# A change to a kernel

A Trainium2 kernel in Tile. Each change is traced through the code before it is run; then its result is given, and at the end why.

## The inputs

From the reference program:

~~~python
kernel_name = 'mk_perceiver_d4_seqx_r4_c9b012'
~~~

The reference program's inputs, by name, type and shape:

~~~text
x: float32 [32, 32, 256]
ctx_768: float32 [32, 257, 192]
L0_xattn_Wq: float32 [256, 256]
L0_xattn_bq: float32 [256]
L0_xattn_Wk: float32 [192, 256]
L0_xattn_bk: float32 [256]
L0_xattn_Wv: float32 [192, 256]
L0_xattn_bv: float32 [256]
L0_xattn_Wo: float32 [256, 256]
L0_xattn_bo: float32 [256]
L0_attn_Wq: float32 [256, 256]
L0_attn_Wk: float32 [256, 256]
L0_attn_Wv: float32 [256, 256]
L0_attn_Wo: float32 [256, 256]
L0_attn_Wqp: float32 [256, 256]
L0_attn_Wkp: float32 [256, 256]
L0_attn_lambda_raw: float32 [16]
L0_ffn_gate_w: float32 [256, 8]
L0_ffn_gate_b: float32 [8]
L0_ffn_w1: float32 [8, 256, 1024]
L0_ffn_b1: float32 [8, 1024]
L0_ffn_w2: float32 [8, 1024, 256]
L0_ffn_b2: float32 [8, 256]
L1_xattn_Wq: float32 [256, 256]
L1_xattn_bq: float32 [256]
L1_xattn_Wk: float32 [192, 256]
L1_xattn_bk: float32 [256]
L1_xattn_Wv: float32 [192, 256]
L1_xattn_bv: float32 [256]
L1_xattn_Wo: float32 [256, 256]
L1_xattn_bo: float32 [256]
L1_attn_w_qkv: float32 [256, 768]
L1_attn_w_out: float32 [256, 256]
L1_attn_b_out: float32 [256]
L1_attn_gamma: float32 [256]
L1_attn_beta: float32 [256]
L1_ffn_gate: float32 [256, 16]
L1_ffn_W1: float32 [16, 256, 512]
L1_ffn_b1: float32 [16, 512]
L1_ffn_W2: float32 [16, 512, 256]
L1_ffn_b2: float32 [16, 256]
L2_xattn_Wq: float32 [256, 512]
L2_xattn_Wk: float32 [192, 512]
L2_xattn_Wv: float32 [192, 512]
L2_xattn_Wo: float32 [512, 256]
L2_xattn_bo: float32 [256]
L2_attn_attention_mask: int32 [4, 512]
L2_attn_ln_attn_g: float32 [256]
L2_attn_ln_attn_b: float32 [256]
L2_attn_Wq: float32 [256, 256]
L2_attn_bq: float32 [256]
L2_attn_Wk: float32 [256, 256]
L2_attn_bk: float32 [256]
L2_attn_Wv: float32 [256, 256]
L2_attn_bv: float32 [256]
L2_attn_ln_conv_g: float32 [256]
L2_attn_ln_conv_b: float32 [256]
L2_attn_conv_w: float32 [256, 64, 4]
L2_attn_conv_b: float32 [256]
L2_attn_ln_boom_g: float32 [256]
L2_attn_ln_boom_b: float32 [256]
L2_attn_Wb: float32 [1024, 256]
L2_attn_bb: float32 [1024]
L2_attn_Wu: float32 [256, 1024]
L2_attn_bu: float32 [256]
L2_ffn_Wr: float32 [256, 8]
L2_ffn_br: float32 [8]
L2_ffn_W1: float32 [8, 256, 256]
L2_ffn_b1: float32 [8, 256]
L2_ffn_W2: float32 [8, 256, 256]
L2_ffn_b2: float32 [8, 256]
L3_xattn_Wq: float32 [256, 256]
L3_xattn_bq: float32 [256]
L3_xattn_Wk: float32 [192, 256]
L3_xattn_bk: float32 [256]
L3_xattn_Wv: float32 [192, 256]
L3_xattn_bv: float32 [256]
L3_attn_Wq: float32 [256, 16, 16]
L3_attn_Wk: float32 [256, 16, 16]
L3_attn_Wv: float32 [256, 16, 16]
L3_attn_Wout: float32 [16, 16, 256]
L3_ffn_qw: float32 [256, 256]
L3_ffn_qb: float32 [256]
L3_ffn_kw: float32 [256, 64]
L3_ffn_kb: float32 [64]
L3_ffn_vw: float32 [256, 64]
L3_ffn_vb: float32 [64]
L3_ffn_ow: float32 [256, 256]
L3_ffn_ob: float32 [256]
L3_ffn_gate_w: float32 [256, 8]
L3_ffn_w1: float32 [8, 256, 512]
L3_ffn_w2: float32 [8, 512, 256]
L3_ffn_norm1_w: float32 [256]
L3_ffn_norm2_w: float32 [256]
~~~

## The kernel

This version passes the check below. Parts that the changes do not touch are left out, as marked.

~~~python
from contextlib import ExitStack
import concourse.bass as bass
import concourse.tile as tile
from concourse import mybir
from concourse.masks import make_identity
from concourse._compat import with_exitstack
F32 = mybir.dt.float32
U32 = mybir.dt.uint32
I32 = mybir.dt.int32
AF = mybir.ActivationFunctionType
ALU = mybir.AluOpType
AX = mybir.AxisListType
PSUM = bass.MemoryType.PSUM
P = 128
B, S, D = 32, 32, 256
NT = B * S // P
NH = 2
HT = NT // NH
DC = 192
LK = 257
# ... lines 21 to 32 left out
def _offsets(sizes):
    at, out = 0, {}
# ... lines 35 to 40 left out
class Kernel:
# ... lines 42 to 49 left out
        self.small = pool("small", bufs=4)
# ... lines 51 to 53 left out
        self.xg = self.t(dram, [MOST_ROWS, D], "xg")
        self.yg = self.t(dram, [MOST_ROWS, D], "yg")
    def t(self, pool, shape, tag, bufs=None):
        self.n += 1
        kw = {} if bufs is None else {"bufs": bufs}
        return pool.tile(list(shape), F32, tag=tag, name=f"{tag}_{self.n}", **kw)
    def tu(self, pool, shape, tag, bufs=None):
        self.n += 1
        return pool.tile(list(shape), U32, tag=tag, name=f"{tag}_{self.n}", bufs=bufs)
    def mm_ps(self):
        return self.t(self.ps_m, [P, 512], "mm")
    def sc_ps(self):
        return self.t(self.ps_s, [P, 2, 512], "sc")
    def tp_ps(self):
        return self.mm_ps()
    def mm(self, out, lhsT, rhs, start=True, stop=True):
        self.nc.tensor.matmul(out, lhsT, rhs, start=start, stop=stop)
    def copy(self, out, in_):
        self.flip ^= 1
        if self.flip:
            self.nc.vector.tensor_copy(out, in_)
        else:
            self.nc.scalar.copy(out, in_)
    def col(self, name, i):
        s = COL_AT[name].start + i
        return self.cols[:, s : s + 1]
    def cst(self, name):
        return self.consts[:, CONST_AT[name]]
# ... lines 82 to 99 left out
    def rsqrt(self, var, n, eps, scale=1.0):
# ... lines 101 to 106 left out
        for _ in range(3):
# ... lines 108 to 113 left out
        self.ident = self.t(self.const, [P, P], "ident")
        make_identity(nc, self.ident)
        self.ones = self.t(self.const, [P, P], "ones")
# ... lines 117 to 126 left out
        self.parity = self.t(self.const, [P, 2], "parity")
# ... lines 128 to 132 left out
        one = self.t(self.small, [P, S], "one32", 1)
# ... lines 134 to 138 left out
    def clear_places(self):
        z = self.t(self.act, [P, D], "h", 4)
        self.nc.gpsimd.memset(z, 0.0)
        for i in range(MOST_ROWS // (8 * P)):
            self.nc.sync.dma_start(self.xg[i * 8 * P : (i + 1) * 8 * P, :].rearrange("(p j) d -> p j d", j=8), z.unsqueeze(1).to_broadcast([P, 8, D]))
    def load_ctx(self):
        nc, a = self.nc, self.a
        self.ctxA = self.t(self.const, [P, B * LK], "ctxA")
        self.ctxB = self.t(self.const, [P, B // 2 * LK], "ctxB")
        self.lastA = self.t(self.const, [P, B], "lastA")
        self.lastB = self.t(self.const, [P, B // 2], "lastB")
        self.lastZ = self.t(self.const, [P, B], "lastZ")
        nc.gpsimd.memset(self.lastZ, 0.0)
        self.lastB64 = self.t(self.const, [64, B], "lastB64")
        n = 4 * LK
        for g in range(8):
            s = slice(g * n, (g + 1) * n)
            nc.scalar.dma_start(self.ctxA[:, s], a["ctxT"][0:P, s])
            rest = a["ctxT"][P:DC, s].rearrange("p (i o k) -> p o i k", o=2, k=LK)
            for odd in range(2):
                nc.scalar.dma_start(
                    self.ctxB[64 * odd : 64 * odd + 64, g * 2 * LK : (g + 1) * 2 * LK].rearrange("p (i k) -> p i k", k=LK), rest[:, odd]
                )
            for ctx, last, m in ((self.ctxA, self.lastA, 4), (self.ctxB, self.lastB, 2)):
                v = ctx.rearrange("p (b k) -> p b k", k=LK)[:, g * m : (g + 1) * m, :]
                by = last[:, g * m : (g + 1) * m]
                nc.vector.tensor_copy(by.unsqueeze(2), v[:, :, LK - 1 : LK])
                nc.vector.tensor_tensor(v, v, by.unsqueeze(2).to_broadcast([P, m, LK]), ALU.subtract)
            for odd in range(2):
                r = slice(64 * odd, 64 * odd + 64)
                nc.vector.tensor_copy(
                    self.lastZ[r, 4 * g : 4 * g + 4].rearrange("p (i o) -> p o i", o=2)[:, odd], self.lastB[r, 2 * g : 2 * g + 2]
                )
        for odd in range(2):
            nc.sync.dma_start(self.lastB64.rearrange("p (i o) -> p o i", o=2)[:, odd], self.lastB[64 * odd : 64 * odd + 64, :])
    def of_last(self, out, w, b0, b1, bias):
        for f in range(2):
            fs = slice(f * P, (f + 1) * P)
            ps = self.mm_ps()
            self.mm(ps[:, 0 : b1 - b0], w[:, 0, fs], self.lastA[:, b0:b1], True, False)
            self.mm(ps[:, 0 : b1 - b0], w[:, 1, fs], self.lastZ[:, b0:b1], False, True)
            self.nc.scalar.activation(out[:, f, b0:b1], ps[:, 0 : b1 - b0], AF.Identity, bias=self.col(bias, f))
    def transpose_tile(self, src, dst, c0, gb=None):
        nc = self.nc
        tp = self.tp_ps()
        for c in range(2):
            nc.tensor.transpose(tp[:, c * P : (c + 1) * P], src[:, c * P : (c + 1) * P], self.ident)
        if gb is None:
            self.copy(dst[:, :, c0 : c0 + P], tp[:, 0:256].rearrange("p (c t) -> p c t", c=2))
        else:
            for c in range(2):
                nc.vector.tensor_scalar(
                    dst[:, c, c0 : c0 + P], tp[:, c * P : (c + 1) * P], self.col(gb[0], c), self.col(gb[1], c), ALU.mult, ALU.add
                )
    def norm(self, src, dst=None):
        nc = self.nc
        mv = self.t(self.small, [P, HT, 2], "mv")
        for i in range(HT):
            st = self.t(self.small, [P, 6], "st")
            nc.vector.bn_stats(st, src[i])
            nc.vector.bn_aggr(mv[:, i, :], st)
        rstd = self.rsqrt(mv[:, :, 1], HT, EPS)
        out = []
        for i in range(HT):
            h = dst[i] if dst else self.t(self.act, [P, D], "h", 4)
            nc.vector.tensor_scalar(h, src[i], mv[:, i, 0:1], rstd[:, i : i + 1], ALU.subtract, ALU.mult)
            out.append(h)
        return out
    def norm_T(self, src, dst=None, gb=None):
        halves = []
        for hf in range(NH):
            hT = self.t(self.act, [P, 2, 512], "hT", 3)
            s = slice(hf * HT, (hf + 1) * HT)
            for i, h in enumerate(self.norm(src[s], dst[s] if dst else None)):
                self.transpose_tile(h, hT, i * P, gb)
            halves.append(hT)
        return halves
    def project_T(self, dst, hT, w, nc_out, bias=None, func=AF.Identity):
        for f in range(nc_out):
            ps = self.mm_ps()
            for c in range(2):
                self.mm(ps, w[:, c, f * P : (f + 1) * P], hT[:, c, :], c == 0, c == 1)
            if bias is None and func is AF.Identity:
                self.copy(dst[:, f, :], ps)
            elif bias is None:
                self.nc.scalar.activation(dst[:, f, :], ps, func)
            else:
                self.nc.scalar.activation(dst[:, f, :], ps, func, bias=self.col(bias, f))
    def project_out(self, aT, w, n_in):
        ps = self.mm_ps()
        for c in range(n_in):
            self.mm(ps[:, 0:D], aT(c), w[:, c, :], c == 0, c == n_in - 1)
        return ps[:, 0:D]
    def add_row(self, row):
        for i in range(NT):
            self.nc.gpsimd.tensor_tensor(self.x[i], self.x[i], row, ALU.add)
    def softmax_row(self, src, p, g, scale, mx, sm):
        self.nc.scalar.activation(p[:, g, :], src, AF.Exp, bias=mx[:, g : g + 1], scale=scale, accum_out=sm[:, g : g + 1])
    def xattn_heads(self, L, clip=None):
        nc, a, tc = self.nc, self.a, self.tc
        scale = 0.25
        pre = f"L{L}_xattn_"
        wq = self.load_w(a[pre + "Wq"])
        wk, wv = self.load_wc(a[pre + "Wk"]), self.load_wc(a[pre + "Wv"])
# ... lines 243 to 376 stand in the diff
        vmean = self.t(pool, [P, 2, B], "vmean", 1)
        def clip(n, src, junk, most, mx):
            nc.vector.tensor_scalar(junk, src, float("inf"), 0.0, ALU.is_le, ALU.add, accum_out=count[:, n : n + 1])
            held = self.t(pool, [P, 2, LK], "held", 2)
            for g in range(2):
                nc.vector.tensor_scalar(held[:, g, :], src[:, g, :], most, -most, ALU.min, ALU.max, accum_out=mx[:, g : g + 1])
            return held
        def end(hf, aT):
            if hf == 0:
                meanA = self.t(pool, [P, B], "meanA", 1)
                nc.vector.tensor_reduce(meanA, self.ctxA.rearrange("p (b k) -> p b k", k=LK), AX.X, ALU.add)
                meanB = self.t(pool, [P, B // 2], "meanB", 1)
                nc.vector.tensor_reduce(meanB, self.ctxB.rearrange("p (b k) -> p b k", k=LK), AX.X, ALU.add)
                for f in range(2):
                    fs = slice(f * P, (f + 1) * P)
                    ps = self.sc_ps()
                    for odd in range(2):
                        r = slice(odd * 64, odd * 64 + 64)
# ... lines 395 to 403 stand in the diff
                self.mm(ps[:, 0:1], self.ones, row)
                nc.vector.tensor_scalar(bad, ps[:, 0:1], float(B * 16 * S * LK) - 0.5, None, ALU.is_lt)
            for f in range(2):
                nc.vector.copy_predicated(
                    aT[:, f, :].rearrange("p (b q) -> p b q", q=S),
                    bad.bitcast(U32).unsqueeze(2).to_broadcast([P, 16, S]),
                    vmean[:, f, hf * 16 : hf * 16 + 16].unsqueeze(2).to_broadcast([P, 16, S]),
                )
        return {"clip": clip, "end": end}
    def turned(self, pool, wk, nf, tag):
        w = self.t(pool, [P, nf, DC], tag, 1)
        for f in range(nf):
            fs = slice(f * P, (f + 1) * P)
            tp = self.tp_ps()
            self.nc.tensor.transpose(tp[:, 0:P], wk[:, 0, fs], self.ident)
            self.nc.tensor.transpose(tp[:, P:DC], wk[0:64, 1, fs], self.ident[0:64, 0:64])
            self.copy(w[:, f, :], tp[:, 0:DC])
        return w
    def keys_rows(self, pool, i, bufs=2):
        nc = self.nc
        rows = self.t(pool, [P, 2, 2, DC], "rows", bufs)
        tp = self.tp_ps()
        for o in range(2):
            for j in range(2):
                k0 = (2 * i + o) * LK + j * P
                nc.tensor.transpose(tp[:, (2 * o + j) * P : (2 * o + j + 1) * P], self.ctxA[:, k0 : k0 + P], self.ident)
        self.copy(rows[:, :, :, 0:P], tp.rearrange("p (o j d) -> p o j d", o=2, j=2))
        tp = self.tp_ps()
        for j in range(2):
            k0 = i * LK + j * P
            nc.tensor.transpose(tp[:, j * P : (j + 1) * P], self.ctxB[:, k0 : k0 + P], self.ident)
        self.copy(rows[:, :, :, P:DC], tp[:, 0:256].rearrange("p (j o d) -> p o j d", j=2, o=2))
        return rows
    def shifted(self, out, in_, by):
        self.flip ^= 1
        if self.flip:
            self.nc.vector.tensor_scalar(out, in_, by, None, ALU.add)
        else:
            self.nc.scalar.activation(out, in_, AF.Identity, bias=by)
    def xattn_turned(self):
        nc, a, tc = self.nc, self.a, self.tc
        pre = "L2_xattn_"
        scale = 64 ** -0.5
        NQ, BQ, TQ = 4, 8, 256
        bo = self.load_row(pre + "bo")
        with ExitStack() as st:
            pool = self.big = st.enter_context(tc.tile_pool(name="xa2", bufs=2))
            wq = self.load_w(a[pre + "Wq"], "e1", 2)
            wk = self.load_wc(a[pre + "Wk"], "e1", 2)
            wv = self.load_wc(a[pre + "Wv"], "e2", 2)
            wo = self.load_w(a[pre + "Wo"], "e2", 2)
            wkT = self.turned(pool, wk, 4, "wkT")
            hT = self.norm_T(self.x)
            self.add_row(bo)
            def queries(n):
                q = self.t(pool, [P, 4, TQ], "q", 1)
                ts = slice(n % 2 * TQ, n % 2 * TQ + TQ)
                for f in range(4):
                    if f % 2 == 0:
                        ps = self.mm_ps()
                    for c in range(2):
                        self.mm(ps[:, f % 2 * TQ : f % 2 * TQ + TQ], wq[:, c, f * P : (f + 1) * P], hT[n // 2][:, c, ts], c == 0, c == 1)
                    if f % 2 == 1:
                        self.copy(q[:, f - 1 : f + 1, :], ps.rearrange("p (f t) -> p f t", f=2))
                uA = self.t(pool, [P, BQ, 8, S], "uA", 2)
                uB = self.t(pool, [P, BQ // 2, 8, S], "uB", 2)
                for f in range(4):
                    ps = self.sc_ps()
                    heads = [slice(64 * e, 64 * e + 64) for e in range(2)]
                    for e, es in enumerate(heads):
                        self.mm(ps[:, e, 0:TQ], wkT[es, f, 0:P], q[es, f, :])
                    for o in range(2):
                        for e, es in enumerate(heads):
                            qs = q[es, f, :].rearrange("p (i o s) -> p o i s", o=2, s=S)[:, o]
                            self.mm(ps[64 * o : 64 * o + 64, e, TQ : TQ + P], wkT[es, f, P:DC], qs)
                    hs = slice(2 * f, 2 * f + 2)
                    self.copy(uA[:, :, hs, :].rearrange("p b e s -> p e b s"), ps[:, :, 0:TQ].rearrange("p e (b s) -> p e b s", s=S))
                    self.copy(uB[:, :, hs, :].rearrange("p b e s -> p e b s"), ps[:, :, TQ : TQ + P].rearrange("p e (b s) -> p e b s", s=S))
                return uA, uB
            def front(n, i, uA, uB):
                b0 = n * BQ + 2 * i
                scs = [self.sc_ps(), self.sc_ps()]
                for g in range(2):
                    gs = slice(4 * g, 4 * g + 4)
                    for o, sc in enumerate(scs):
                        self.mm(sc[:, g, 0:LK], uA[:, 2 * i + o, gs, :], self.ctxA[:, (b0 + o) * LK : (b0 + o + 1) * LK], True, False)
                    for o, sc in enumerate(scs):
                        r = slice(64 * o, 64 * o + 64)
                        self.mm(sc[:, g, 0:LK], uB[r, i, gs, :], self.ctxB[r, b0 // 2 * LK : (b0 // 2 + 1) * LK], False, True)
                out = []
                for sc in scs:
                    p = self.t(pool, [P, 2, LK], "p", 4)
                    mx = self.t(self.small, [P, 2], "mx")
                    sm = self.t(self.small, [P, 2], "sm")
                    nc.vector.reduce_max(mx, sc[:, :, 0:LK], axis=AX.X)
                    nc.vector.tensor_scalar(mx, mx, -scale, None, ALU.mult)
                    for g in range(2):
                        self.softmax_row(sc[:, g, 0:LK], p, g, scale, mx, sm)
                    nc.vector.reciprocal(sm, sm)
                    for g in range(2):
                        nc.vector.tensor_scalar(p[:, g, 0:256], p[:, g, 0:256], sm[:, g : g + 1], None, ALU.mult)
                    out.append(p)
                return out
            def back(n, i, uA, uB, ps_):
                b0 = n * BQ + 2 * i
                rows = self.keys_rows(pool, b0 // 2)
                pTs = []
                for p in ps_:
                    tp = self.tp_ps()
# ... lines 513 to 515 left out
                    pT = self.t(pool, [P, 2, 256], "pT", 2)
# ... lines 517 to 526 left out
                flat = lambda v: v.rearrange("p h s -> p (h s)")
# ... lines 528 to 530 left out
            def values(n, uA, uB):
                ps = self.sc_ps()
                for f in range(4):
                    for o in range(2):
                        r = slice(64 * o, 64 * o + 64)
                        for e in range(2):
                            h = 2 * f + e
                            out = ps[64 * e : 64 * e + 64, o, f * P : (f + 1) * P]
                            self.mm(out, wv[:, 0, h * 64 : h * 64 + 64], uA.rearrange("p (i o) h s -> p o i h s", o=2)[:, o, :, h, :], True, False)
                    for o in range(2):
                        r = slice(64 * o, 64 * o + 64)
                        for e in range(2):
                            h = 2 * f + e
                            out = ps[64 * e : 64 * e + 64, o, f * P : (f + 1) * P]
                            self.mm(out, wv[r, 1, h * 64 : h * 64 + 64], uB[r, :, h, :], False, True)
                oT = self.t(pool, [P, 4, TQ], "oT", 1)
                for o in range(2):
                    self.copy(
                        oT.rearrange("p f (i o s) -> p o f i s", o=2, s=S)[:, o], ps[:, o, :].rearrange("p (f i s) -> p f i s", f=4, s=S)
                    )
                for t in range(2):
                    self.onto_x(2 * n + t, self.project_out(lambda c: oT[:, c, t * P : (t + 1) * P], wo, 4))
            before = None
            for n in range(NQ):
                u = queries(n)
                for i in range(BQ // 2):
# ... lines 557 to 561 left out
                    before = (n, i, *u, p)
            back(*before)
            values(NQ - 1, *before[2:4])
    def xattn_one(self):
        nc, a, tc = self.nc, self.a, self.tc
        pre = "L3_xattn_"
        wq, wk, wv = self.load_w(a[pre + "Wq"]), self.load_wc(a[pre + "Wk"]), self.load_wc(a[pre + "Wv"])
        bv = self.load_row(pre + "bv")
        scale = D ** -0.5
        every = lambda v, o: v.rearrange("p (i o) -> p o i", o=2)[:, o]
        with ExitStack() as st:
            pool = st.enter_context(tc.tile_pool(name="xa3", bufs=2))
            wkT = self.turned(pool, wk, 2, "wkT")
            kb = self.t(pool, [P, 2, B], "kb", 1)
            for f in range(2):
                fs = slice(f * P, (f + 1) * P)
# ... lines 578 to 612 left out
            last = self.t(pool, [P, NT], "last", 1)
            nc.vector.tensor_copy(last, lastS[:, 0:NT])
            def front(i):
                sc = self.sc_ps()
                for k in range(2):
                    for b4 in range(4):
                        b = 4 * i + b4
                        u, ctx, c = ((uA, self.ctxA, b), (uB, self.ctxB, b // 2))[k]
                        self.mm(sc[b4 * S : b4 * S + S, 0, 0:LK], u[:, b * S : b * S + S], ctx[:, c * LK : (c + 1) * LK], k == 0, k == 1)
                rows = [self.keys_rows(pool, 2 * i + k, 4) for k in range(2)]
                p = self.t(pool, [P, 1, LK], "p", 2)
                mx = self.t(self.small, [P, 2], "mx")
                sm = self.t(self.small, [P, 2], "sm")
                s = last[:, i : i + 1]
                nc.vector.reduce_max(mx[:, 0:1], sc[:, 0, 0:LK], axis=AX.X)
                nc.vector.tensor_scalar(mx[:, 0:1], mx[:, 0:1], s, -scale, ALU.add, ALU.mult)
                nc.vector.scalar_tensor_tensor(mx[:, 0:1], s, scale, mx[:, 0:1], ALU.mult, ALU.add)
                self.softmax_row(sc[:, 0, 0:LK], p, 0, scale, mx, sm)
                nc.vector.reciprocal(sm[:, 0:1], sm[:, 0:1])
                return p, sm, rows
            def back(i, p, sm, rows):
                tp = self.tp_ps()
                for j in range(2):
                    nc.tensor.transpose(tp[:, j * P : (j + 1) * P], p[:, 0, j * P : (j + 1) * P], self.ident)
                pT = self.t(pool, [P, 2, P], "pT", 2)
# ... lines 638 to 645 left out
                tp = self.tp_ps()
# ... lines 647 to 660 left out
            before = None
            for i in range(NT):
# ... lines 663 to 665 left out
                before = got
            back(NT - 1, *before)
    def parted(self, dst, f, ps, bias=None, bias1=None):
        nc = self.nc
        src = ps.rearrange("p (b s) -> p b s", s=S)
        if bias is None:
            nc.vector.tensor_scalar(dst[:, f, :, 0, :], src, self.parity[:, 0:1], None, ALU.mult)
            nc.scalar.activation(dst[:, f, :, 1, :], src, AF.Copy, scale=self.parity[:, 1:2])
        else:
            nc.vector.tensor_scalar(dst[:, f, :, 0, :], src, bias, self.parity[:, 0:1], ALU.add, ALU.mult)
            nc.scalar.activation(dst[:, f, :, 1, :], src, AF.Identity, bias=bias1, scale=self.parity[:, 1:2])
    def attention(self, pool, wv, bv, wo, soften, causal, end):
        nc = self.nc
        quarter = [slice(32 * r, 32 * r + 32) for r in range(4)]
        def front(hf, i, parts, hT):
            ts = slice(i * P, (i + 1) * P)
            scs = [self.sc_ps(), self.sc_ps()]
# ... lines 683 to 704 left out
            pT = self.t(pool, [P, 512], "spT", 2)
            nc.vector.transpose(pT, p.rearrange("p h k -> p (h k)"))
            return hf * HT + i, v, pT
        def back(t, v, pT):
            scs = [self.sc_ps(), self.sc_ps()]
            for f in range(2):
                for r, rs in enumerate(quarter):
                    for b, bs in enumerate(quarter):
                        at = (2 * r + f) * 64
                        out = scs[b // 2][rs, b % 2, 0:P].rearrange("p (e f s) -> p f e s", e=2, f=2)[:, f]
                        self.mm(out, v[bs, f * P + 32 * r : f * P + 32 * r + 32], pT[bs, at : at + 64])
            oT = self.t(pool, [P, 2, P], "soT", 2)
            odd = self.parity[:, 1:2].bitcast(U32).unsqueeze(2).unsqueeze(3).to_broadcast([P, 2, 2, S])
            for k, sc in enumerate(scs):
                src = sc[:, :, 0:P].rearrange("p b (e f s) -> p e b f s", e=2, f=2)
                dst = oT.rearrange("p f (b s) -> p b f s", s=S)[:, 2 * k : 2 * k + 2]
                nc.scalar.copy(dst, src[:, 0])
                nc.vector.copy_predicated(dst, odd, src[:, 1])
            end(t, self.project_out(lambda c: oT[:, c, :], wo, 2))
        before = []
# ... lines 725 to 759 left out
    def l0_attn(self):
        nc, a, tc = self.nc, self.a, self.tc
        w = {n: self.load_w(a["L0_attn_" + n]) for n in ("Wq", "Wqp", "Wk", "Wkp", "Wv", "Wo")}
        hT = self.norm_T(self.x)
# ... lines 764 to 768 left out
        with ExitStack() as st:
            pool = st.enter_context(tc.tile_pool(name="sa0", bufs=1))
            W = [P, 2, 2, 512]
            def phases(hf):
                t = self.t(pool, W, "t", 1)
                th = self.t(pool, W, "th", 1)
                kt, kc, ks = (self.t(pool, [P, 2, 16, 2, S], n, 1) for n in ("kt", "kc", "ks"))
                qc, qs = (self.t(pool, [P, 2, 512], n, 1) for n in ("qc", "qs"))
                for n, (wt, wp) in enumerate((("Wq", "Wqp"), ("Wk", "Wkp"))):
                    for f in range(2):
                        fs = slice(f * P, (f + 1) * P)
# ... lines 780 to 875 left out
    def gates(self, hT, w, E, row=None):
        nc = self.nc
        lg = self.t(self.small, [P, NT, E], "lg", 1)
        for hf in range(NH):
# ... lines 880 to 892 left out
        W = [P, NT, E, E]
        other = lg.unsqueeze(2).to_broadcast(W)
        own = lg.unsqueeze(3).to_broadcast(W)
# ... lines 896 to 902 left out
        before = self.t(self.small, [P, NT, E], "top_n", 1)
        nc.vector.reduce_sum(before, gt, axis=AX.X)
        m = self.t(self.small, [P, NT, E], "top_m", 1)
        nc.vector.tensor_scalar(m, before, k - 0.5, None, ALU.is_lt)
        self.before = before
# ... lines 908 to 910 left out
        W = [P, NT, E]
        r = self.t(self.small, [P, NT], "wo_r", 1)
        nc.vector.reduce_max(r, lg, axis=AX.X)
# ... lines 914 to 921 left out
        nc.vector.reduce_sum(r, e, axis=AX.X)
# ... lines 923 to 927 left out
    def moe(self, pool, hT, E, H, w1, w2, b1, func, comb, acc, b2=None):
# ... lines 929 to 948 left out
        before = None
# ... lines 950 to 967 left out
        W = [P, NT, E]
        flat = lambda v: v.rearrange("p t e -> p (t e)")
        ps = self.mm_ps()
# ... lines 971 to 973 left out
        sums = self.t(self.small, [P, NT + 1, E], "sums", 1)
# ... lines 975 to 980 left out
    def places(self, pool, rank, comb, E, K, cap):
        nc = self.nc
        W, WK = [P, NT, E], [P, NT, K, E]
        seq = self.seq
        eid = seq[:, 0:E].unsqueeze(1).to_broadcast(W)
        held = self.t(pool, W, "pl_held", 1)
        nc.vector.tensor_scalar(held, rank, cap - 1.0, None, ALU.min)
        at = self.t(pool, W, "pl_at", 1)
# ... lines 989 to 999 left out
        for name, src in (("to", full), ("of", at), ("by", kept)):
# ... lines 1001 to 1010 left out
    def moe_rows(self, pool, h, E, H, K, cap, w1, w2, b1, func, m, comb, acc, b2=None):
# ... lines 1012 to 1014 left out
        to, of, by = self.places(pool, rank, comb, E, K, cap)
        rows = E * cap
# ... lines 1017 to 1058 left out
        before = None
# ... lines 1060 to 1108 left out
        nc.vector.reduce_max(top, total, axis=AX.X)
        flag = self.tu(self.small, [P, 1], "flag", 1)
        nc.vector.tensor_scalar(flag, top, cap + 0.5, None, ALU.is_gt)
        more = nc.values_load(flag[0:1, 0:1], min_val=0, max_val=1, skip_runtime_bounds_check_because="a comparison's result")
# ... lines 1113 to 1162 left out
        pre = "L2_attn_"
        wq, wk, wv = (self.load_w(a[pre + n]) for n in ("Wq", "Wk", "Wv"))
        rows = {n: self.load_row(pre + n) for n in ("conv_b", "bq", "bk", "bv", "bu")}
# ... lines 1166 to 1246 left out
        pre = "L3_ffn_"
        vb, ob, n1, n2 = (self.load_row(pre + n) for n in ("vb", "ob", "norm1_w", "norm2_w"))
# ... lines 1249 to 1294 left out
    k.xattn_heads(1, clip=1e4)
# ... lines 1296 to 1309 left out
    same = p[:, None] // S == p[None, :] // S
# ... lines 1311 to 1357 left out
~~~

## The check

Each version is built for the chip and then run in the instruction-level simulator with its race detector on. The run must end, and the outputs must be finite and agree with the reference within bounds. A version can fail by a data race, a semaphore race, a deadlock, NaN or inf, wrong values, a read of memory that it has not written, or a refusal by the build. The simulator fills memory that was never written with NaN and refuses most reads of bytes that still belong to an earlier tile. Tile gives a tile its slot at its first write; tiles of one tag take their slots in the order in which the code first writes them, while other ready work may be reordered; a deadlock over slots is found when the kernel is built. The race detector takes semaphore waits and drains, with what follows from them, as order. Queue order serves between TensorE's matmuls and transposes, except in the row-tile case below; on another engine it does not order a compute instruction's write after an earlier compute instruction's read, whatever the distance. It also counts as data races, when nothing orders them, two engines on one PSUM bank and 32-partition quadrant, reads included; two matmuls from different row tiles of one tiling mode into one bank and quadrant; and two Pool instructions in which different Q7 cores both read or both write the same 16 partitions, the cores being counted from each operand's start partition. A wait on an engine's compute instruction covers its earlier compute instructions. Most reads of SBUF or PSUM bytes last written under another tensor's name are refused, padding included.

## Change 1, to the kernel above

~~~diff
--- before.py
+++ after.py
@@ -243,134 +243,272 @@
         wo = self.load_w(a[pre + "Wo"])
         bo = self.load_row(pre + "bo")
         with ExitStack() as st:
-            pool = st.enter_context(tc.tile_pool(name=f"xa{L}", bufs=2))
+            outer = st.enter_context(tc.tile_pool(name=f"xo{L}", bufs=2))
             hT = self.norm_T(self.x)
             self.add_row(bo)
-            bq = self.t(pool, [P, 2, 2], "bq", 1)
+            aT = [self.t(outer, [P, 2, 512], "aT", 2) for _ in range(NH)]
+            bq = self.t(outer, [P, 2, 2], "bq", 1)
             at = COL_AT[pre + "bq"]
             nc.vector.tensor_tensor(
                 bq, self.cols[:, at].unsqueeze(2).to_broadcast([P, 2, 2]), self.parity.unsqueeze(1).to_broadcast([P, 2, 2]), ALU.mult
             )
-            qx, aT = [], []
-            for hf in range(NH):
-                q = self.t(pool, [P, 2, 16, 2, S], "qx", 2)
-                for f in range(2):
-                    ps = self.mm_ps()
-                    for c in range(2):
-                        self.mm(ps, wq[:, c, f * P : (f + 1) * P], hT[hf][:, c, :], c == 0, c == 1)
-                    self.parted(q, f, ps, self.col(pre + "bq", f), bq[:, f, 1:2])
-                qx.append(q)
-                aT.append(self.t(pool, [P, 2, 512], "aT", 2))
-            kb = self.t(pool, [P, 2, B], "kb", 1)
+            kb = self.t(outer, [P, 2, B], "kb", 1)
+            vb = self.t(outer, [P, 2, B], "vb", 1)
             self.of_last(kb, wk, 0, 8, pre + "bk")
-            vb = self.t(pool, [P, 2, B], "vb", 1)
-            guard = self.nan_guard(vb, wv, pool) if clip else None
-            def keys_values(i):
-                bs = (2 * i, 2 * i + 1)
-                rows = (slice(0, 64), slice(64, P))
-                kts = [self.t(pool, [P, 2, LK], "kt", 4) for _ in bs]
-                vs = [self.t(pool, [P, 2, D], "v", 4) for _ in bs]
-                for f in range(2):
-                    fs = slice(f * P, (f + 1) * P)
-                    pss = [self.mm_ps() for _ in bs]
-                    for b, ps in zip(bs, pss):
-                        self.mm(ps[:, 0:LK], wk[:, 0, fs], self.ctxA[:, b * LK : (b + 1) * LK], True, False)
-                    for r, ps in zip(rows, pss):
-                        self.mm(ps[:, 0:LK], wk[r, 1, fs], self.ctxB[r, i * LK : (i + 1) * LK], False, True)
-                    for b, ps, kt in zip(bs, pss, kts):
-                        nc.scalar.activation(kt[:, f, :], ps[:, 0:LK], AF.Identity, bias=kb[:, f, b : b + 1])
-                pss = [self.mm_ps() for _ in bs]
-                for j in range(2):
-                    for b, ps in zip(bs, pss):
-                        k0 = b * LK + j * P
-                        self.mm(ps[:, j * D : (j + 1) * D], self.ctxA[:, k0 : k0 + P], wv[:, 0, :], True, False)
-                    for r, ps in zip(rows, pss):
-                        k0 = i * LK + j * P
-                        self.mm(ps[:, j * D : (j + 1) * D], self.ctxB[r, k0 : k0 + P], wv[r, 1, :], False, True)
-                for ps, v in zip(pss, vs):
-                    self.copy(v, ps.rearrange("p (j d) -> p j d", j=2))
-                return kts, vs
-            def front(b, kt):
-                q = qx[b // 16]
-                out = []
-                scs = [self.sc_ps(), self.sc_ps()]
-                for f in range(2):
-                    for r in range(4):
-                        rs = slice(32 * r, 32 * r + 32)
-                        self.mm(scs[r // 2][64 * f : 64 * f + 64, r % 2, 0:LK], q[rs, f, b % 16, :, :], kt[rs, f, :])
-                for k, sc in enumerate(scs):
-                    p = self.t(pool, [P, 2, LK], "p", 4)
-                    mx = self.t(self.small, [P, 2], "mx")
-                    sm = self.t(self.small, [P, 2], "sm")
-                    src = sc[:, :, 0:LK]
-                    if clip:
-                        src = guard["clip"](2 * b + k, src, p, clip / scale, mx)
-                    else:
-                        nc.vector.reduce_max(mx, src, axis=AX.X)
-                    nc.vector.tensor_scalar(mx, mx, -scale, None, ALU.mult)
-                    for g in range(2):
-                        self.softmax_row(src[:, g, :], p, g, scale, mx, sm)
-                    nc.vector.reciprocal(sm, sm)
-                    nc.vector.tensor_scalar(p[:, 0, 0:256], p[:, 0, 0:256], sm[:, 0:1], None, ALU.mult)
-                    nc.gpsimd.tensor_tensor(p[:, 1, 0:256], p[:, 1, 0:256], sm[:, 1:2].to_broadcast([P, 256]), ALU.mult)
-                    out.append(p)
-                return out
-            def back(b, ps_, v, o):
-                pT = self.t(pool, [P, 2, 4, P], "pT", 2)
-                for j in range(2):
-                    tp = self.tp_ps()
-                    for r in range(4):
-                        nc.tensor.transpose(tp[:, r * P : (r + 1) * P], ps_[r // 2][:, r % 2, j * P : (j + 1) * P], self.ident)
-                    self.copy(pT[:, j], tp.rearrange("p (r t) -> p r t", r=4))
-                for f in range(2):
-                    for j in range(2):
-                        for r in range(4):
-                            rs = slice(32 * r, 32 * r + 32)
-                            out = o[rs, (b % 2 * 2 + f) * 64 : (b % 2 * 2 + f + 1) * 64]
-                            self.mm(out, v[:, j, f * P + 32 * r : f * P + 32 * r + 32], pT[:, j, r, f * 64 : f * 64 + 64], j == 0, j == 1)
-            def own(i, o):
-                src = o[:, 0:256].rearrange("p (b f e s) -> p e f b s", b=2, f=2, e=2)
-                tmp = self.t(pool, [P, 2, 2, S], "own", 2)
-                dst = aT[i // 8].rearrange("p f (b s) -> p f b s", s=S)[:, :, i % 8 * 2 : i % 8 * 2 + 2, :]
-                for f in range(2):
-                    nc.vector.tensor_scalar(tmp[:, f], src[:, 0, f], self.parity[:, 0:1], None, ALU.mult)
-                    nc.vector.scalar_tensor_tensor(dst[:, f], src[:, 1, f], self.parity[:, 1:2], tmp[:, f], ALU.mult, ALU.add)
+            def queries(pool):
+                qx = []
+                for hf in range(NH):
+                    q = self.t(pool, [P, 2, 16, 2, S], "qx", 2)
+                    for f in range(2):
+                        ps = self.mm_ps()
+                        for c in range(2):
+                            self.mm(ps, wq[:, c, f * P : (f + 1) * P], hT[hf][:, c, :], c == 0, c == 1)
+                        self.parted(q, f, ps, self.col(pre + "bq", f), bq[:, f, 1:2])
+                    qx.append(q)
+                return qx
             def project(hf):
-                if hf == 0:
-                    self.of_last(vb, wv, 0, B, self.value_bias(L))
                 v = aT[hf].rearrange("p f (b s) -> p f b s", s=S)
                 for f in range(2):
                     nc.vector.tensor_tensor(
                         v[:, f], v[:, f], vb[:, f, hf * 16 : hf * 16 + 16].unsqueeze(2).to_broadcast([P, 16, S]), ALU.add
                     )
-                if guard:
-                    guard["end"](hf, aT[hf])
                 for i in range(HT):
                     self.onto_x(hf * HT + i, self.project_out(lambda c: aT[hf][:, c, i * P : (i + 1) * P], wo, 2))
-            before = None
-            for i in range(B // 2):
-                kts, vs = keys_values(i)
-                if i == 0:
-                    self.of_last(kb, wk, 8, B, pre + "bk")
-                for o2 in range(2):
-                    p = front(2 * i + o2, kts[o2])
-                    if before is not None:
-                        if before[0] % 2 == 0:
-                            o = self.mm_ps()
-                        back(*before, o)
-                        if before[0] % 2 == 1:
-                            own(i - 1, o)
-                            if i == B // 4 and not guard:
-                                project(0)
-                    before = (2 * i + o2, p, vs[o2])
-            back(*before, o)
-            own(B // 2 - 1, o)
-            if guard:
+            with tc.tile_pool(name=f"xa{L}", bufs=2) as pool:
+                qx = queries(pool)
+                W = [P, B // 2, 4, 2]
+                last, most, sums = (self.t(pool, W, n, 1) for n in ("last", "most", "sums"))
+                heads = self.t(pool, [P, 4], "heads", 1)
+                nc.vector.reduce_sum(heads, self.cst("hm16").rearrange("p (r e) -> p r e", e=2), axis=AX.X)
+                def last_scores(b0, b1):
+                    n = b1 - b0
+                    prod = self.t(pool, [P, 2, 16, 2, S], "prod", 1)
+                    for f in range(2):
+                        nc.gpsimd.tensor_tensor(
+                            prod[:, f, 0:n].rearrange("p b e s -> p b (e s)"),
+                            qx[b0 // 16][:, f, b0 % 16 : b0 % 16 + n].rearrange("p b e s -> p b (e s)"),
+                            kb[:, f, b0:b1].unsqueeze(2).to_broadcast([P, n, 2 * S]), ALU.mult,
+                        )
+                    ps = self.mm_ps()
+                    for b in range(n):
+                        for f in range(2):
+                            self.mm(ps[64 * f : 64 * f + 64, 4 * b : 4 * b + 4], prod[:, f, b, :, :], heads)
+                    nc.vector.tensor_scalar(
+                        last[:, b0 // 2 : b1 // 2].rearrange("p i r o -> p i o r"),
+                        ps[:, 0 : 4 * n].rearrange("p (i o r) -> p i o r", o=2, r=4), scale, None, ALU.mult,
+                    )
+                def keys(i):
+                    kt = self.t(pool, [P, 2, 2, 256], "kt", 2)
+                    pss = [self.mm_ps() for _ in range(2)]
+                    ctx = self.ctxA[:, 2 * i * LK : (2 * i + 2) * LK].rearrange("p (o k) -> p o k", k=LK)[:, :, 0:256]
+                    for f, ps in enumerate(pss):
+                        self.mm(ps.rearrange("p (o k) -> p o k", o=2), wk[:, 0, f * P : (f + 1) * P], ctx, True, False)
+                    for n in range(2):
+                        for o in range(2):
+                            f, r = n ^ o, slice(64 * o, 64 * o + 64)
+                            self.mm(pss[f][:, o * 256 : o * 256 + 256], wk[r, 1, f * P : (f + 1) * P], self.ctxB[r, i * LK : i * LK + 256], False, n == 1)
+                    for f, ps in enumerate(pss):
+                        nc.scalar.copy(kt[:, f], ps.rearrange("p (o k) -> p o k", o=2))
+                    return kt
+                def values(i):
+                    v = self.t(pool, [P, 2, 2, D], "v", 3)
+                    pss = [self.mm_ps() for _ in range(2)]
+                    for j in range(2):
+                        for o, ps in enumerate(pss):
+                            k0 = (2 * i + o) * LK + j * P
+                            self.mm(ps[:, j * D : (j + 1) * D], self.ctxA[:, k0 : k0 + P], wv[:, 0, :], True, False)
+                        for o, ps in enumerate(pss):
+                            r, k0 = slice(64 * o, 64 * o + 64), i * LK + j * P
+                            self.mm(ps[:, j * D : (j + 1) * D], self.ctxB[r, k0 : k0 + P], wv[r, 1, :], False, True)
+                    for o, ps in enumerate(pss):
+                        nc.vector.tensor_copy(v[:, o], ps.rearrange("p (j d) -> p j d", j=2))
+                    return v
+                def front(i, kt):
+                    scs = [self.sc_ps(), self.sc_ps()]
+                    for o in range(2):
+                        for f in range(2):
+                            for r in range(4):
+                                rs, b = slice(32 * r, 32 * r + 32), 2 * i + o
+                                self.mm(
+                                    scs[r // 2][64 * f : 64 * f + 64, r % 2, o * 256 : o * 256 + 256],
+                                    qx[b // 16][rs, f, b % 16, :, :], kt[rs, f, o, :],
+                                )
+                    out = []
+                    for k, sc in enumerate(scs):
+                        p = self.t(pool, [P, 2, 2, 256], "p", 4)
+                        less = self.t(self.small, [P, 2, 2], "less")
+                        src = sc.rearrange("p r (o k) -> p r o k", o=2)
+                        la, mx, sm = (v[:, i, 2 * k : 2 * k + 2, :] for v in (last, most, sums))
+                        nc.vector.reduce_max(mx, src, axis=AX.X)
+                        nc.vector.scalar_tensor_tensor(mx, mx, scale, la, ALU.mult, ALU.add)
+                        nc.vector.tensor_tensor(mx, mx, la, ALU.max)
+                        nc.vector.tensor_tensor(less, la, mx, ALU.subtract)
+                        for g in range(2):
+                            for o in range(2):
+                                nc.scalar.activation(
+                                    p[:, g, o, :], src[:, g, o, :], AF.Exp, bias=less[:, g, o : o + 1], scale=scale, accum_out=sm[:, g, o : o + 1]
+                                )
+                        nc.scalar.activation(less, less, AF.Exp)
+                        nc.vector.tensor_tensor(sm, sm, less, ALU.add)
+                        r = self.t(self.small, [P, 2, 2], "over")
+                        nc.vector.reciprocal(r, sm)
+                        for g, eng in enumerate((nc.vector, nc.gpsimd)):
+                            eng.tensor_tensor(p[:, g], p[:, g], r[:, g].unsqueeze(2).to_broadcast([P, 2, 256]), ALU.mult)
+                        out.append(p)
+                    return out
+                def back(i, o, ps_, v):
+                    pT = self.t(pool, [P, 2, 4, P], "pT", 2)
+                    for j in range(2):
+                        tp = self.tp_ps()
+                        for r in range(4):
+                            nc.tensor.transpose(tp[:, r * P : (r + 1) * P], ps_[r // 2][:, r % 2, o, j * P : (j + 1) * P], self.ident)
+                        self.copy(pT[:, j], tp.rearrange("p (r t) -> p r t", r=4))
+                    ps = self.mm_ps()
+                    for f in range(2):
+                        for j in range(2):
+                            for r in range(4):
+                                rs = slice(32 * r, 32 * r + 32)
+                                self.mm(
+                                    ps[rs, f * 64 : f * 64 + 64], v[:, o, j, f * P + 32 * r : f * P + 32 * r + 32],
+                                    pT[:, j, r, f * 64 : f * 64 + 64], j == 0, j == 1,
+                                )
+                    src = ps[:, 0:P].rearrange("p (f e s) -> p e f s", f=2, e=2)
+                    own = self.t(pool, [P, 2, S], "own", 2)
+                    b = 2 * i + o
+                    dst = aT[b // 16].rearrange("p f (b s) -> p f b s", s=S)[:, :, b % 16, :]
+                    nc.vector.tensor_scalar(own, src[:, 0], self.parity[:, 0:1], None, ALU.mult)
+                    nc.vector.scalar_tensor_tensor(dst, src[:, 1], self.parity[:, 1:2], own, ALU.mult, ALU.add)
+                last_scores(0, 8)
+                kt, v = keys(0), values(0)
+                before = None
+                for i in range(B // 2):
+                    p = front(i, kt)
+                    if i + 1 < B // 2:
+                        kt = keys(i + 1)
+                    if before:
+                        back(i - 1, 0, *before)
+                    before_v = v
+                    if i + 1 < B // 2:
+                        v = values(i + 1)
+                    if before:
+                        back(i - 1, 1, *before)
+                    before = (p, before_v)
+                    if i == 0:
+                        self.of_last(kb, wk, 8, B, pre + "bk")
+                        last_scores(8, 16)
+                        last_scores(16, B)
+                        self.of_last(vb, wv, 0, B, self.value_bias(L))
+                    if i == B // 4 and not clip:
+                        project(0)
+                for o in range(2):
+                    back(B // 2 - 1, o, *before)
+                if clip:
+                    good = self.t(self.small, [P, 4], "good", 1)
+                    junk = self.t(pool, [P, 128], "junk", 1)
+                    flat = lambda v: v.rearrange("p i r o -> p (i r o)")
+                    for n, (v, by, op) in enumerate(((most, clip, ALU.is_le), (most, 200.0 - clip, ALU.is_ge), (sums, 3e38, ALU.is_le))):
+                        nc.vector.tensor_scalar(junk, flat(v), by, 0.0, op, ALU.add, accum_out=good[:, n : n + 1])
+                    nc.vector.reduce_sum(good[:, 3:4], good[:, 0:3], axis=AX.X)
+                    ps = self.mm_ps()
+                    self.mm(ps[:, 0:1], self.ones, good[:, 3:4])
+                    flag = self.tu(self.small, [P, 1], "flag", 1)
+                    nc.vector.tensor_scalar(flag, ps[:, 0:1], 3.0 * P * 128 - 0.5, None, ALU.is_lt)
+            if clip:
+                again = nc.values_load(flag[0:1, 0:1], min_val=0, max_val=1, skip_runtime_bounds_check_because="a comparison's result")
+                with tc.If(again > 0), tc.tile_pool(name=f"xg{L}", bufs=2) as pool:
+                    self.xattn_guarded(pool, queries(pool), kb, wk, wv, aT, clip)
                 project(0)
             project(1)
+    def xattn_guarded(self, pool, qx, kb, wk, wv, aT, clip):
+        nc = self.nc
+        scale = 0.25
+        guard = self.nan_guard(wv, pool)
+        def keys_values(i):
+            bs = (2 * i, 2 * i + 1)
+            rows = (slice(0, 64), slice(64, P))
+            kts = [self.t(pool, [P, 2, LK], "kt", 4) for _ in bs]
+            vs = [self.t(pool, [P, 2, D], "v", 4) for _ in bs]
+            for f in range(2):
+                fs = slice(f * P, (f + 1) * P)
+                pss = [self.mm_ps() for _ in bs]
+                for b, ps in zip(bs, pss):
+                    self.mm(ps[:, 0:LK], wk[:, 0, fs], self.ctxA[:, b * LK : (b + 1) * LK], True, False)
+                for r, ps in zip(rows, pss):
+                    self.mm(ps[:, 0:LK], wk[r, 1, fs], self.ctxB[r, i * LK : (i + 1) * LK], False, True)
+                for b, ps, kt in zip(bs, pss, kts):
+                    nc.scalar.activation(kt[:, f, :], ps[:, 0:LK], AF.Identity, bias=kb[:, f, b : b + 1])
+            pss = [self.mm_ps() for _ in bs]
+            for j in range(2):
+                for b, ps in zip(bs, pss):
+                    k0 = b * LK + j * P
+                    self.mm(ps[:, j * D : (j + 1) * D], self.ctxA[:, k0 : k0 + P], wv[:, 0, :], True, False)
+                for r, ps in zip(rows, pss):
+                    k0 = i * LK + j * P
+                    self.mm(ps[:, j * D : (j + 1) * D], self.ctxB[r, k0 : k0 + P], wv[r, 1, :], False, True)
+            for ps, v in zip(pss, vs):
+                self.copy(v, ps.rearrange("p (j d) -> p j d", j=2))
+            return kts, vs
+        def front(b, kt):
+            q = qx[b // 16]
+            out = []
+            scs = [self.sc_ps(), self.sc_ps()]
+            for f in range(2):
+                for r in range(4):
+                    rs = slice(32 * r, 32 * r + 32)
+                    self.mm(scs[r // 2][64 * f : 64 * f + 64, r % 2, 0:LK], q[rs, f, b % 16, :, :], kt[rs, f, :])
+            for k, sc in enumerate(scs):
+                p = self.t(pool, [P, 2, LK], "p", 4)
+                mx = self.t(self.small, [P, 2], "mx")
+                sm = self.t(self.small, [P, 2], "sm")
+                src = sc[:, :, 0:LK]
+                src = guard["clip"](2 * b + k, src, p, clip / scale, mx)
+                nc.vector.tensor_scalar(mx, mx, -scale, None, ALU.mult)
+                for g in range(2):
+                    self.softmax_row(src[:, g, :], p, g, scale, mx, sm)
+                nc.vector.reciprocal(sm, sm)
+                nc.vector.tensor_scalar(p[:, 0, 0:256], p[:, 0, 0:256], sm[:, 0:1], None, ALU.mult)
+                nc.gpsimd.tensor_tensor(p[:, 1, 0:256], p[:, 1, 0:256], sm[:, 1:2].to_broadcast([P, 256]), ALU.mult)
+                out.append(p)
+            return out
+        def back(b, ps_, v, o):
+            pT = self.t(pool, [P, 2, 4, P], "pT", 2)
+            for j in range(2):
+                tp = self.tp_ps()
+                for r in range(4):
+                    nc.tensor.transpose(tp[:, r * P : (r + 1) * P], ps_[r // 2][:, r % 2, j * P : (j + 1) * P], self.ident)
+                self.copy(pT[:, j], tp.rearrange("p (r t) -> p r t", r=4))
+            for f in range(2):
+                for j in range(2):
+                    for r in range(4):
+                        rs = slice(32 * r, 32 * r + 32)
+                        out = o[rs, (b % 2 * 2 + f) * 64 : (b % 2 * 2 + f + 1) * 64]
+                        self.mm(out, v[:, j, f * P + 32 * r : f * P + 32 * r + 32], pT[:, j, r, f * 64 : f * 64 + 64], j == 0, j == 1)
+        def own(i, o):
+            src = o[:, 0:256].rearrange("p (b f e s) -> p e f b s", b=2, f=2, e=2)
+            tmp = self.t(pool, [P, 2, 2, S], "own", 2)
+            dst = aT[i // 8].rearrange("p f (b s) -> p f b s", s=S)[:, :, i % 8 * 2 : i % 8 * 2 + 2, :]
+            for f in range(2):
+                nc.vector.tensor_scalar(tmp[:, f], src[:, 0, f], self.parity[:, 0:1], None, ALU.mult)
+                nc.vector.scalar_tensor_tensor(dst[:, f], src[:, 1, f], self.parity[:, 1:2], tmp[:, f], ALU.mult, ALU.add)
+        before = None
+        for i in range(B // 2):
+            kts, vs = keys_values(i)
+            for o2 in range(2):
+                p = front(2 * i + o2, kts[o2])
+                if before is not None:
+                    if before[0] % 2 == 0:
+                        o = self.mm_ps()
+                    back(*before, o)
+                    if before[0] % 2 == 1:
+                        own(i - 1, o)
+                before = (2 * i + o2, p, vs[o2])
+        back(*before, o)
+        own(B // 2 - 1, o)
+        for hf in range(NH):
+            guard["end"](hf, aT[hf])
     def value_bias(self, L):
         return "L1_xattn_bv_" if L else "L0_xattn_bv"
-    def nan_guard(self, vb, wv, pool):
+    def nan_guard(self, wv, pool):
         nc = self.nc
         count = self.t(pool, [P, B * 2], "count", 1)
         bad = self.t(pool, [P, 1], "bad", 1)
@@ -395,9 +533,7 @@
                         every = lambda v: v.rearrange("p (i o) -> p o i", o=2)[:, odd]
                         self.mm(ps[:, odd, 0:16], wv[:, 0, fs], every(meanA), True, False)
                         self.mm(ps[:, odd, 0:16], wv[r, 1, fs], meanB[r, :], False, True)
-                        nc.vector.scalar_tensor_tensor(
-                            every(vmean[:, f, :]), ps[:, odd, 0:16], 1.0 / LK, every(vb[:, f, :]), ALU.mult, ALU.add
-                        )
+                        nc.vector.tensor_scalar(every(vmean[:, f, :]), ps[:, odd, 0:16], 1.0 / LK, None, ALU.mult)
                 row = self.t(self.small, [P, 1], "row_n")
                 nc.vector.reduce_sum(row, count, axis=AX.X)
                 ps = self.mm_ps()
~~~

### Trace

1. Hunks.
- Hunk 1, `xattn_heads`: new pool `xo{L}` holds `aT`, `bq`, `kb`, `vb`. Pool `xa{L}` holds `qx`, `last`, `most`, `sums`, `heads`, `prod`, `kt` (2 slots), `v` (3), `p` (4), `pT`, `own`, `junk`. `small` gains `less`, `over`, `good` and one more tile of its tag `flag`. Key 256 leaves the matmuls and is handled by `last_scores`. `keys`, `values`, `back`, `last_scores` use "mm" banks, `front` uses "sc". The old path moves to `xattn_guarded` under `tc.If`. `nan_guard` loses `vb`.
- Hunk 2, `end`: `vmean` is written without `vb`.

2. Is the algebra of key 256 kept? `load_ctx` subtracts the last column from every key, so the true score is q·k' + q·kb, and key 256 has k' = 0. `last` = scale·q·kb. `mx` becomes max(scale·max q·k' + la, la) and `less` = la − mx. Thus exp(scale·src + less) is the shifted true exponent, and exp(less) is the term of key 256, added to `sm`. Its value row is zero and `vb` is added in `project`. This matches the old softmax.

3. `heads`: `prod[:, f, b]` is [128, 64] as lhsT, the output partition is 64f + (e, s), and the column is 4b + r. The score matmul contracts partitions 32r..32r+31 into the same partition layout, so `heads[p, r]` must be 1 where p // 32 == r. It is `hm16` viewed as (r e) with e = 2, summed over e, which needs 8 columns. The lines defining `hm16` are left out. Every matmul here has start and stop set, so nothing accumulates. For n = 16 the columns are 0..63 of one bank.

4. Who writes `last` before `front` reads it? `last_scores(0, 8)` covers i = 0..3 and reads `kb[:, :, 0:8]`, written by `of_last(kb, wk, 0, 8, ...)`. At the end of trip 0, `of_last(kb, wk, 8, B)` precedes `last_scores(8, 16)` (i = 4..7, `qx[0]` columns 8..15) and `last_scores(16, B)` (i = 8..15, `qx[1]` columns 0..15). The view "p (i o r) -> p i o r" agrees with column 4b + r for b = 2i + o. `front(4)` comes three trips later, so all reads are covered.

5. Accumulation in `keys`. Each `pss[f]` opens with one K = 128, start=True matmul over all 512 columns and 128 partitions. The second-stage order is:
- n=0, o=0: f=0, rows 0:64, columns 0:256, bank A
- n=0, o=1: f=1, rows 64:128, columns 256:512, bank B
- n=1, o=0: f=1, rows 0:64, columns 0:256, bank B
- n=1, o=1: f=0, rows 64:128, columns 256:512, bank A

Each (f, o) region gets exactly one addition onto set bits. By the Trainium skill, "PSUM — Partial Sum Buffer", the last flag has no effect, so the sums are right if the writes are ordered.

6. Are those writes ordered? `wk[r, 1, ...]` and `self.ctxB[r, ...]` start at partition 0 for o = 0 and 64 for o = 1, both with K = 64. These are two row tiles of one tiling mode. The outputs `pss[f][:, ...]` span all four quadrants. Bank B is written by row tile 64 and then at once by row tile 0, and bank A by row tile 0 and, three instructions later, by row tile 64. The same skill page says different row tiles cannot access one bank at the same time and that software must synchronise them; the collision goes by bank and quadrant, so disjoint columns do not separate them. Tile gives two TensorE instructions queue order only, and the check excludes queue order across row tiles. All four matmuls are traced back to back with no other engine's instruction between them. Their inputs `wk` and `ctxB` were loaded earlier, so no wait among them covers an earlier one of the four. The `nc.scalar.copy(kt[:, f], ...)` comes only after all four. The removed `keys_values` avoided this with `for r, ps in zip(rows, pss)`, one PSUM tile per row tile. No line orders the new pairs: this is a row-tile bank conflict, first in `keys(0)` and again on every trip through `keys(15)`.

7. Do the other matmul groups share the fault? In `values`, row tile o writes only `pss[o]`. For j = 1, start=True clears the bank's bits after j = 0's group has finished, and the data stays. In `front`, row tile r (K = 32) writes `scs[r // 2][.., r % 2]`, a bank of its own: 4 row tiles, 4 banks, with o choosing columns 0:256 or 256:512. In `back`, K = 128 throughout. Per quadrant the order is f0j0 (start), f0j1, f1j0 (start), f1j1, so each group closes before the next clear. None of these mixes row tiles of one tiling mode in one bank.

8. Two engines on one bank? `keys` banks are read by ScalarE alone, `values`, `back` and `last_scores` banks by VectorE alone. In `front`, `reduce_max` reads `src` on VectorE and the activations read it on ScalarE. The activations take `less`, which derives from that `reduce_max`, so a semaphore chain separates them.

9. Slots. `kt`: `keys(i+1)` takes the slot of kt(i−1), last read in `front(i−1)`; 2 suffice. `v`: `values(i+1)` is written while v(i−1) awaits `back(i-1, 1)` and v(i) is live: 3 of 3. On the next trip `values(i+2)` needs v(i−1), released by `back(i-1, 1)`, which is traced earlier. `p`: `front(i)` writes 2 while 2 of trip i−1 are live: 4 of 4, and those of i−2 were freed in trip i−1. `prod` has 1 slot, reused in sequence. "mm" needs two live at once, in `keys` and `values`; its `bufs` line is left out. No cycle shows.

10. `project(0)` without clip runs at i = 8. It needs `aT[0]` for b = 0..15; `back(7, 1)` writes b = 15 earlier in trip 8, and `vb` was written at trip 0. With clip both projections follow the `If`. `most` and `sums` hold 16·4·2 = 128 columns, matching `junk` and `3.0 * P * 128`. `good[:, 0:3]` is written before its sum.

11. Operands and space. GpSimd touches only SBUF tiles (`prod`, `qx`, `kb`, `p`, `r`), each starting at partition 0 over 128 partitions, so each core keeps its 16 partitions. No VectorE instruction has two PSUM inputs. Old pool per partition: qx 16, aT 8, kt 8, v 8, p 8, pT 8, own 1 KiB, about 57, plus `held` 4 with clip. New: qx 16, prod 8, kt 8, v 12, p 16, pT 8, statistics 2.5, outer 8.5, about 79 KiB. That is growth of roughly 20 KiB beside 48 KiB of `ctxA` and `ctxB`. The other pools' sizes are left out, so the total cannot be formed. `flag` lives in `small` and outlasts pool `xa{L}`. In hunk 2, `project` now adds `vb` after `end`, so dropping it from `vmean` is consistent.

12. Weighing. The row-tile conflict of step 6 follows from printed lines and holds on every schedule, in the first call of `xattn_heads`. A refusal for SBUF space would come earlier, but it rests on totals that are not printed. Values, written bits and slot counts close. The forecast is a data race on the PSUM banks of `keys(0)`.

Verdict before the run: it fails with a data race (chance of passing: 14 in 100).

### Result

The version failed with a data race.

~~~text
PsumBankConflict: PSUM bank conflict (core 0): PE WRITE(mm_88_401) and the earlier PE WRITE(mm_88_401) both use PSUM bank 3, partitions 0-31, and nothing orders them: the earlier instruction is PE instruction #48 and engine PE is only synchronized with PE instructions through #26. PSUM collision: two Tensor Engine matmuls from different row tiles (stationary operands at SBUF partitions 64 and 0, tiling mode 64x128) write the same PSUM bank quadrant (partitions 0-127 and 0-127) without ordering. The PE array runs different row tiles of one tiling mode concurrently; on trn2 this is NRT error 1004 (PSUM_COLLISION) at 4 or more fp32 columns per matmul and silently wrong sums at 1-2 columns.
Prior Instruction I-405 :  PE Matmult wait:S[DMAHW5_49]>=32 out=[dt.float32@mm_88_401_set+256:[[512, 128], [1, 256]]] in=[dt.float32@ctxB_22_117_set+263168:[[4112, 64], [1, 256]], dt.float32@w_29_207_set+33152:[[512, 64], [1, 128]]] start_tensor_calc=False stop_tensor_calc=False tile_size=(64, 128) tile_position=(64, 0) 
Current Instruction I-406 :  PE Matmult out=[dt.float32@mm_88_401_set:[[512, 128], [1, 256]]] in=[dt.float32@ctxB_22_117_set:[[4112, 64], [1, 256]], dt.float32@w_29_207_set+384:[[512, 64], [1, 128]]] start_tensor_calc=False stop_tensor_calc=True tile_size=(64, 128) tile_position=(0, 0)  update:S[PE_49]+=5
~~~

## Trying a fix

Step 6 found this: I-405 (row tile 64, columns 256:512) and I-406 (row tile 0, columns 0:256) are the f = 1 writes of `keys(0)` into mm_88_401, bank 3. A repair must give each row tile its own bank, as `values` does.

~~~diff
--- before.py
+++ after.py
@@ -301,13 +301,14 @@
                     kt = self.t(pool, [P, 2, 2, 256], "kt", 2)
                     pss = [self.mm_ps() for _ in range(2)]
-                    ctx = self.ctxA[:, 2 * i * LK : (2 * i + 2) * LK].rearrange("p (o k) -> p o k", k=LK)[:, :, 0:256]
-                    for f, ps in enumerate(pss):
-                        self.mm(ps.rearrange("p (o k) -> p o k", o=2), wk[:, 0, f * P : (f + 1) * P], ctx, True, False)
-                    for n in range(2):
-                        for o in range(2):
-                            f, r = n ^ o, slice(64 * o, 64 * o + 64)
-                            self.mm(pss[f][:, o * 256 : o * 256 + 256], wk[r, 1, f * P : (f + 1) * P], self.ctxB[r, i * LK : i * LK + 256], False, n == 1)
-                    for f, ps in enumerate(pss):
-                        nc.scalar.copy(kt[:, f], ps.rearrange("p (o k) -> p o k", o=2))
+                    for f in range(2):
+                        fs, ks = slice(f * P, (f + 1) * P), slice(f * 256, f * 256 + 256)
+                        for o, ps in enumerate(pss):
+                            k0 = (2 * i + o) * LK
+                            self.mm(ps[:, ks], wk[:, 0, fs], self.ctxA[:, k0 : k0 + 256], True, False)
+                        for o, ps in enumerate(pss):
+                            r = slice(64 * o, 64 * o + 64)
+                            self.mm(ps[:, ks], wk[r, 1, fs], self.ctxB[r, i * LK : i * LK + 256], False, True)
+                    for o, ps in enumerate(pss):
+                        nc.scalar.copy(kt[:, :, o], ps.rearrange("p (f k) -> p f k", f=2))
                     return kt
                 def values(i):
~~~

Row tile 64 * o now writes only `pss[o]`, so no bank sees two row tiles. The f = 1 start clears written bits only after the f = 0 sums are complete, and `kt` keeps its layout (f, o, key). Two matmuls per call are added, but no tile or slot. The run had reached the simulator, so space and slots held. What remains is a fault hidden behind this one: the left-out `hm16`, or the path around the `If`. A pass is likely. Chance of passing: 85 in 100.

The patched version passed the check.

The run confirms the cause and the repair, which cures the fault (not run on a chip). The pass does not show that the branch under `tc.If` ran. "A repair must give each row tile its own bank" says too much: a wait between the two writes would also order them. "no bank sees two row tiles" holds for row tiles of one tiling mode within one `keys` call, not across slot reuse, where the copy out of the bank stands between. Given up are the 512-column opening matmuls, now four of 256.

## Why change 1 failed

The deciding rule is from the Trainium skill, "PSUM — Partial Sum Buffer": unordered writes from different row tiles of one tiling mode into one bank and quadrant collide, and disjoint columns do not help. The fault matters on a chip too: that page reports an error from 4 fp32 columns, and these matmuls write 256 (not run on a chip).

The trace in hindsight. Steps 5 and 6 decided it: they listed the order and named the bank B pair in `keys(0)`. Step 6's "no wait among them covers an earlier one" holds: I-405 does carry a wait, on DMAHW5, but that wait comes before I-405's own write, so it cannot order I-406 after it. Step 8 is false in "`values`, `back` and `last_scores` banks by VectorE alone": in `back` the transposes' banks are read through `self.copy`, which alternates between VectorE and ScalarE. Each such tile still has one reading engine, so the step's conclusion stands. Steps 3, 9 and 11 rested on left-out lines (`hm16`, the "mm" `bufs`, pool sizes). The failing version built, which settles the space and slot doubts, and the patched version's pass bears out `heads`. The bank A pair was not reported and is gone in the patched version.

To carry over. When matmuls from different row tiles of one tiling mode (here K = 64 operands starting at partitions 0 and 64) are regrouped over PSUM tiles, list row tile, bank and quadrants for each one: two such row tiles may write the same bank and quadrant only with a wait or an explicit drain between the writes, whatever the columns.
